# A change to a kernel

A Trainium2 kernel in Tile. Each change is traced through the code before it is run; then its result is given, and at the end why.

## The inputs

From the reference program:

~~~python
kernel_name = 'mk_seq_postln_d2_jaxref_r8_34c032'
~~~

The reference program's inputs, by name, type and shape:

~~~text
L0_attn_hidden_states: float32 [2, 512, 512]
L0_attn_Wq: float32 [4096, 512]
L0_attn_bq: float32 [4096]
L0_attn_Wk: float32 [1024, 512]
L0_attn_bk: float32 [1024]
L0_attn_Wv: float32 [1024, 512]
L0_attn_bv: float32 [1024]
L0_attn_Wo: float32 [512, 4096]
L0_attn_M: float32 [8, 128, 128]
L0_attn_z: float32 [8, 128]
L0_ffn_w_gate: float32 [1376, 512]
L0_ffn_w_up: float32 [1376, 512]
L0_ffn_w_down: float32 [512, 1376]
L1_attn_Wqkv: float32 [512, 384]
L1_attn_bqkv: float32 [384]
L1_attn_Wo: float32 [128, 512]
L1_attn_bo: float32 [512]
L1_ffn_w_gate: float32 [1376, 512]
L1_ffn_w_up: float32 [1376, 512]
L1_ffn_w_down: float32 [512, 1376]
~~~

## The kernel

This version passes the check below. Parts that the changes do not touch are left out, as marked.

~~~python
import math
from contextlib import ExitStack
import concourse.bass as bass
import concourse.tile as tile
from concourse import mybir
from concourse.bass import ts
from concourse.masks import make_identity
from concourse._compat import with_exitstack
F32 = mybir.dt.float32
F32R = mybir.dt.float32r
I32, I16, I8 = mybir.dt.int32, mybir.dt.int16, mybir.dt.int8
PE = mybir.EngineType.PE
AF = mybir.ActivationFunctionType
ALU = mybir.AluOpType
AX = mybir.AxisListType
PSUM = bass.MemoryType.PSUM
P = 128
B, S, HID = 2, 512, 512
NT = S // P
NK = HID // P
NH, G, D = 8, 4, 128
INTER = 1376
CHUNKS = [(i, min(P, INTER - i)) for i in range(0, INTER, P)]
GROUPS = [4, 4, 3]
LN_EPS = 1e-5
DEN_EPS = 1e-6
LAST = HID - 1
SQ = 32
LEAD = 6
LENT = 3
EARLY = 2
TOP12 = -4096
BELOW_HALF = 0.5 - 2.0**-13
@with_exitstack
def kernel_body(
    ctx: ExitStack,
    tc: tile.TileContext,
    x_in: bass.AP,
    wq_in: bass.AP,
    bq_in: bass.AP,
    wo0_in: bass.AP,
    m_in: bass.AP,
    z_in: bass.AP,
# ... lines 44 to 53 left out
):
    nc = tc.nc
    ctx.enter_context(tc.manual_schedule(engines={mybir.EngineType.Pool}))
    const = ctx.enter_context(tc.tile_pool(name="const", bufs=1))
    wffn = ctx.enter_context(tc.tile_pool(name="wffn", bufs=1))
    xp = ctx.enter_context(tc.tile_pool(name="xp", bufs=8))
    xtp = ctx.enter_context(tc.tile_pool(name="xtp", bufs=2))
    small = ctx.enter_context(tc.tile_pool(name="small", bufs=4))
    ps = ctx.enter_context(tc.tile_pool(name="ps", bufs=8, space=PSUM))
    ident = const.tile([P, P], F32, tag="ident", name="ident")
    ones = const.tile([P, P], F32, tag="ones", name="ones")
    wqkv = const.tile([P, NK, 3 * D], F32, tag="wqkv", name="wqkv")
    bv = const.tile([P, D], F32, tag="bv", name="bv")
    wo1 = const.tile([D, HID], F32, tag="wo1", name="wo1")
    bo = const.tile([P, HID], F32, tag="bo", name="bo")
    fill = const.tile([P, 16], F32, tag="fill", name="fill")
    nc.gpsimd.memset(fill[0:1, 0:1], 0.0)
    def psum(name):
        return ps.tile([P, 512], F32, tag="mm", name=name)
    xs = [[], []]
    def load_x(b, tiles=range(NT)):
        for t in tiles:
            x = xp.tile([P, HID], F32, tag="x", name=f"x_{b}_{t}")
            eng = nc.scalar if b == 0 and t == 1 else nc.sync
            eng.dma_start(x, x_in[b, ts(t, P), :])
            xs[b].append(x)
    load_x(0, range(2))
    bq = const.tile([D, NH], F32, tag="bq", name="bq")
    z = const.tile([D, NH], F32, tag="z", name="z")
    nc.vector.memset(ones, 1.0)
    make_identity(nc, ident)
    ln_eps = const.tile([P, 1], F32, tag="ln_eps", name="ln_eps")
    nc.vector.memset(ln_eps, LN_EPS)
    minus_half = const.tile([P, 1], F32, tag="minus_half", name="minus_half")
    nc.vector.memset(minus_half, -0.5)
    den_eps = const.tile([P, 1], F32, tag="den_eps", name="den_eps")
    nc.vector.memset(den_eps, DEN_EPS)
    below_half = const.tile([P, 1], F32, tag="below_half", name="below_half")
    nc.vector.memset(below_half, -BELOW_HALF)
    rise = psum("rise")
    for _ in range(8):
        nc.tensor.matmul(rise[:, :P], ones, ones, start=True, stop=True)
    copies = []
    def transposed(rows, name, in_turn=False):
        xt = xtp.tile([P, NK, S], F32, tag="xt", name=f"xt_{name}")
# ... lines 99 to 110 left out
    def layernorm_stats(row, name):
        st = small.tile([P, 6], F32, tag="st", name=f"st_{name}")
        taken[name] = nc.vector.bn_stats(st, row)
        mv = small.tile([P, 2], F32, tag="mv", name=f"mv_{name}", bufs=8)
        nc.vector.bn_aggr(mv, st)
        return root(mv, name)
    def root(mv, name):
        rstd = small.tile([P, 1], F32, tag="rstd", name=f"rstd_{name}", bufs=8)
        nc.gpsimd.tensor_tensor(rstd, mv[:, 1:2], ln_eps, ALU.add)
        nc.gpsimd.tensor_tensor(rstd, rstd, minus_half, ALU.pow)
        return mv, rstd
    def layernorm_apply(out, row, stats):
        mv, rstd = stats
        nc.vector.tensor_scalar(
            out, row, mv[:, 0:1], rstd, ALU.subtract, ALU.mult
        )
    def cut_to_12(y):
        yi = y.bitcast(I32)
        nc.vector.tensor_single_scalar(yi, yi, TOP12, ALU.bitwise_and)
    cut_off = {}
    def truncated_parts(pool, y, n, name):
        a = pool.tile([P, S], I8, tag="tr_a", name=f"ta_{name}")
        b = pool.tile([P, S], I16, tag="tr_b", name=f"tb_{name}")
        nc.scalar.activation(a[:n], y, AF.Relu, bias=below_half[:n])
        cut_off[name] = nc.scalar.activation(
            b[:n], y, AF.Relu, bias=below_half[:n], scale=-1.0
        )
        return a, b
    def largest(blocks, name):
        k = len(blocks)
        mx = small.tile([P, k], F32, tag=f"mx{k}", name=f"mx_{name}", bufs=1)
        for i, w in enumerate(blocks):
            nc.vector.reduce_max(mx[:, i : i + 1], w, AX.X)
        return mx
    def over_partitions(mx, name):
        k = mx.shape[-1]
        pm = psum(f"pmx_{name}")
        nc.tensor.transpose(pm[:k, :P], mx, ident)
        top = small.tile([k, 1], F32, tag=f"top{k}", name=f"top_{name}", bufs=1)
        nc.vector.reduce_max(top, pm[:k, :P], AX.X)
        dg = small.tile([k, k], F32, tag=f"dg{k}", name=f"dg_{name}", bufs=1)
        nc.vector.tensor_scalar_mul(dg, ident[:k, :k], top)
        return dg
    def scales(dg, name):
        k = dg.shape[-1]
        pb = psum(f"pbc_{name}")
        nc.tensor.matmul(pb[:, :k], ones[:k, :], dg, start=True, stop=True)
        sc = const.tile([P, k], F32, tag=f"sc_{name}", name=f"sc_{name}")
        nc.vector.tensor_scalar(sc, pb[:, :k], 1e-30, 3e38, ALU.max, ALU.min)
        inv = const.tile([P, k], F32, tag=f"inv_{name}", name=f"inv_{name}")
        nc.vector.reciprocal(inv, sc)
        return sc, inv
    def compare(junk, t, w, sc, count):
        nc.vector.scalar_tensor_tensor(
            junk, t, sc, w, ALU.mult, ALU.not_equal, accum_out=count
        )
    def total(counts, name):
        tot = small.tile([P, 1], F32, tag="tot", name=f"tot_{name}", bufs=1)
        nc.vector.reduce_sum(tot, counts, AX.X)
        return tot
    def verdict(tot, sc, name):
        k = sc.shape[-1]
        pf = psum(f"pf_{name}")
        nc.tensor.matmul(pf[:, :1], ones, tot, start=True, stop=True)
        yes = small.tile([P, 1], F32, tag="yes", name=f"yes_{name}", bufs=1)
        nc.vector.tensor_scalar(yes, pf[:, :1], 0.0, None, ALU.is_equal)
        no = small.tile([P, 1], F32, tag="no", name=f"no_{name}", bufs=1)
        nc.vector.tensor_scalar(no, pf[:, :1], 0.0, None, ALU.not_equal)
        both = const.tile([P, k + 1], F32, tag=f"eff_{name}", name=f"eff_{name}")
        flag = both[0:1, k : k + 1].bitcast(I32)
        nc.vector.tensor_copy(flag, yes[0:1, 0:1])
        eff = both[:, :k]
        nc.vector.tensor_scalar(eff, sc, yes, no, ALU.mult, ALU.add)
        return flag, eff
    def branch(flag):
        return nc.values_load(flag[0:1, 0:1], engines=[PE], min_val=0, max_val=1)
    def up_weights(gu_in, name, chunks=range(len(CHUNKS))):
        gus = []
        for c in chunks:
            i, n = CHUNKS[c]
            gu = wffn.tile([P, 2, NK, n], F32, tag=f"gu{c}", name=f"gu{name}_{c}")
            at = 2 * HID * i
            nc.sync.dma_start(
                gu.rearrange("p a k i -> p (a k i)"),
                gu_in[at : at + 2 * HID * n].rearrange("(p f) -> p f", p=P),
            )
            gus.append(gu)
        return gus
    def down_weights(wd_in, name):
        wds = []
        for c, (i, n) in enumerate(CHUNKS):
            wd = wdp.tile([P, HID], F32, tag=f"wd{c}", name=f"wd{name}_{c}")
            nc.sync.dma_start(wd[:n], wd_in[i : i + n, :])
            if n < P:
                nc.gpsimd.memset(wd[n:], 0.0)
            wds.append(wd)
        return wds
    def split(b, xt=None):
        hi = xtp.tile([P, NK, S], F32, tag="xt", name=f"xh_{b}").bitcast(F32R)
        los = [pair_tile(f"xl_{b}_{i}").bitcast(F32R) for i in range(2)]
        his = [hi[:, k, :] for k in range(NK)]
        los = [los[k // 2][:, k % 2, :] for k in range(NK)]
        def block(k):
            h, l = his[k], los[k]
            if xt is None:
                rows = psum(f"pt_f0{b}_{k}")
                for t in range(NT):
                    nc.tensor.transpose(rows[:, ts(t, P)], xs[b][t][:, ts(k, P)], ident)
            else:
                rows = xt[:, :, k, :]
                h, l = (u.rearrange("p (t q) -> p t q", t=NT) for u in (h, l))
            return (
                nc.scalar.copy(h, rows),
                nc.vector.tensor_sub(l, rows, h.bitcast(F32)),
            )
        return his + los, block
    def move_squares(squares, xt):
        src = squares.rearrange("p t (k i) -> p (t k) i", k=NK)
        dst = xt.rearrange("p t k i -> p (t k) i")
        for i in range(P // SQ):
            for j in range(P // SQ):
                eng = nc.gpsimd if i == j else nc.scalar if i == (j + 2) % 4 > 0 else nc.sync
                dma = eng.dma_start(dst[ts(j, SQ), :, ts(i, SQ)], src[ts(i, SQ), :, ts(j, SQ)])
                if eng is nc.sync:
                    last = dma
        return last
    wop = ctx.enter_context(tc.tile_pool(name="wop", bufs=6))
    def pair_tile(name):
        return wop.tile([P, 2, HID], F32, tag="wo", name=name)
    BIG = 4096.0
    UPPER = 1.0 - 2.0**-13
    def units(tile):
        return [tile[:, i, :] for i in range(tile.shape[1])]
    def exact_weights(w, parts):
        g, l, d = parts
        nc.scalar.activation(g, w, AF.Copy, scale=UPPER / BIG)
        nc.vector.scalar_tensor_tensor(l, g.bitcast(F32), -BIG, w, ALU.mult, ALU.add)
        nc.vector.tensor_sub(d, l.bitcast(F32), g.bitcast(F32))
    def upper_lower(src, h, m):
        return (
            nc.scalar.activation(h, src, AF.Copy, scale=UPPER),
            nc.vector.tensor_sub(m, src, h.bitcast(F32)),
        )
    def crossed(d, h, m):
        return nc.vector.scalar_tensor_tensor(
            d, m.bitcast(F32), -BIG, h.bitcast(F32), ALU.mult, ALU.add
        )
    def raise_main(p):
        return nc.scalar.activation(p, p, AF.Copy, scale=BIG + 1.0)
    wqp = ctx.enter_context(tc.tile_pool(name="wqp", bufs=4))
    def query_tile(name):
        return wqp.tile([P, 2, HID], F32, tag="wq", name=name)
    def ternary(eng, out, w, factor):
        if eng is nc.scalar:
            eng.activation(out, w, AF.Copy, scale=factor)
        else:
            eng.tensor_scalar(out, w, factor, None, ALU.mult)
    PAIRED = (LEAD - 2, LEAD - 1, len(CHUNKS) - 1)
    ts_up = {}
    def divided(c, a):
        n = CHUNKS[c][1]
        if c not in ts_up:
            t = (pair_tile if c in PAIRED else query_tile)(f"tu_{c}").bitcast(F32R)
            ts_up[c] = t.rearrange("p a (k i) -> p a k i", k=NK)
            if n < P:
                nc.gpsimd.memset(ts_up[c][:, :, :, n:].bitcast(F32), 0.0)
        t = ts_up[c][:, a, :, :n]
        ternary(nc.scalar, t, gus[c][:, a], inv_up[:, a : a + 1])
        return t
    n_first = 2 * LEAD
    counts = const.tile([P, 2 * len(CHUNKS)], F32, tag="counts", name="counts")
    counts_up = counts[:, :n_first], counts[:, n_first:]
    def compare_up(pool, c, a, t):
        n = CHUNKS[c][1]
        junk = pool.tile([P, NK, P], I8, tag="junk", name=f"junk_{c}_{a}", bufs=1)
        i = 2 * c + a
        compare(
            junk[:, :, :n], t.bitcast(F32), gus[c][:, a], sc_up[:, a : a + 1],
            counts[:, i : i + 1],
        )
    with tc.tile_pool(name="a0w", bufs=1) as a0w, tc.tile_pool(name="a0", bufs=2) as a0:
        wq = []
        for h in range(NH):
            if h % 2 == 0:
                two = query_tile(f"wq{h}").rearrange("p a (k d) -> p a k d", k=NK)
            w = two[:, h % 2]
            nc.sync.dma_start(w, wq_in[h])
            wq.append(w)
            if h == 0:
                load_x(0, range(2, NT))
            elif h == 1:
                nc.sync.dma_start(bq, bq_in)
                nc.sync.dma_start(z, z_in)
            elif h == 2:
                load_x(1)
        m = a0w.tile([D, NH, D], F32, tag="m", name="m")
        nc.sync.dma_start(m, m_in)
        wos = []
        for h in range(NH):
            halves = []
            if h == 6:
                gus = up_weights(gu0_in, "0", range(EARLY))
            for j in range(2):
                w = pair_tile(f"wo{h}_{j}")
                nc.sync.dma_start(w, wo0_in[h, :, ts(j, G // 2), :])
                halves.append(w)
            wos.append(halves)
        bqk = const.tile([D, 3], F32, tag="bqk", name="bqk")
        def late_loads():
            gus.extend(up_weights(gu0_in, "0", range(EARLY, len(CHUNKS))))
            nc.sync.dma_start(wqkv, wqkv_in.rearrange("(k p) f -> p k f", p=P))
            nc.sync.dma_start(bqk, bqk_in)
            nc.sync.dma_start(bv, bv_in.to_broadcast([P, D]))
            nc.sync.dma_start(wo1, wo1_in)
            nc.sync.dma_start(bo, bo_in.to_broadcast([P, HID]))
        hosts = [
            u
            for c in range(EARLY, len(CHUNKS))
            for u in units(
                wffn.tile(
                    [P, 2 * CHUNKS[c][1] // P, 512], F32R, tag=f"gu{c}", name=f"host_{c}"
                )
            )
        ]
        def host(n):
            got = hosts[:n]
            del hosts[:n]
            return got
        def single(tag, n, bufs):
            return [
                a0.tile([P, HID], F32R, tag=tag, name=f"host_{tag}{i}", bufs=bufs)
                for i in range(n)
            ]
        even = single("y", 3, 3)
        odd = single("t", 2, 2) + host(1)
        extra = single("wos", 3, 4)
        rooms_q = {1: even, 2: odd, 3: extra, 0: even, 4: odd, 5: even, 6: odd, 7: even}
        high0 = xtp.tile([P, NK, S], F32R, tag="xt", name="xh_a00")
        low0 = xtp.tile([P, NK, S], F32R, tag="xt", name="xl_a00")
        rows3 = [(units(high0), units(low0), host(NK)), tuple(host(NK) for _ in range(3))]
        raw = a0w.tile([P, NK, S], F32, tag="mw", name="xt_raw")
        lows = []
        def first_rows(t):
            pt = psum(f"pt_a00_{t}")
            for k in range(NK):
                done = nc.tensor.transpose(pt[:, ts(k, P)], xs[0][t][:, ts(k, P)], ident)
            pt = pt.rearrange("p (k t) -> p k t", k=NK)
            nc.scalar.copy(raw[:, :2, ts(t, P)], pt[:, :2])
            nc.vector.tensor_copy(raw[:, 2:, ts(t, P)], pt[:, 2:])
            lows.append(upper_lower(pt, high0[:, :, ts(t, P)], low0[:, :, ts(t, P)]))
            return done
        def first_queries():
            pq = psum("pq_0_0")
            done = first_rows(0)
            for t in range(NT):
                if t + 1 < NT:
                    with tc.issue_after(done.ins):
                        done = first_rows(t + 1)
                for k in range(NK):
                    with ExitStack() as tied:
                        if k == 0:
                            tied.enter_context(tc.issue_after(done.ins))
                        done = nc.tensor.matmul(
                            pq[:, ts(t, P)], wq[0][:, k, :], raw[:, k, ts(t, P)],
                            start=(k == 0), stop=(k == NK - 1),
                        )
            return pq
        def later_rows(k):
            pt = psum(f"pt_a01_{k}")
            for t in range(NT):
                nc.tensor.transpose(pt[:, ts(t, P)], xs[1][t][:, ts(k, P)], ident)
            h, m, d = (part[k] for part in rows3[1])
            upper_lower(pt, h, m)
            crossed(d, h, m)
        wq3 = {}
        def query_weights(h, behind=()):
            wq3[h] = rooms_q[h]
            with ExitStack() as tied:
                for step in behind:
                    tied.enter_context(tc.issue_after(step.ins))
                exact_weights(wq[h].rearrange("p k d -> p (k d)"), wq3[h])
        def passes(p, b, h, kinds, start):
            todo = [(wq3[h][i][:, ts(k, D)], rows3[b][i][k]) for i in kinds for k in range(NK)]
            for i, (w, x) in enumerate(todo):
                done = nc.tensor.matmul(
                    p, w, x, start=(start and i == 0), stop=(i == len(todo) - 1),
                    skip_group_check=not start,
                )
            return done
        def main_queries(b, h):
            pq = psum(f"pq_{b}_{h}")
            passes(pq, b, h, (0, 1), True)
            raise_main(pq)
            return b, h, pq
        def cross_queries(b, h, pq):
            if (b, h) != (0, 0):
                passes(pq, b, h, (2,), False)
            e = a0.tile([D, S], F32, tag="e", name=f"e_{b}_{h}")
            nc.scalar.activation(e, pq, AF.Exp, bias=bq[:, h : h + 1])
            r = a0.tile([D, S], F32, tag="r", name=f"r_{b}_{h}")
            nc.scalar.activation(r, pq, AF.Relu, bias=bq[:, h : h + 1])
            q = a0.tile([D, S], F32, tag="q", name=f"q_{b}_{h}", bufs=16)
            nc.vector.scalar_tensor_tensor(q, e, 1.0, r, ALU.min, ALU.add)
            qs[b][h] = q
        def turn_memory():
            for i in range(2):
                pt = psum(f"pt_m_{i}")
                for j in range(4):
                    nc.tensor.transpose(pt[:, ts(j, P)], m[:, 4 * i + j, :], ident)
                nc.scalar.copy(m[:, 4 * i : 4 * i + 4, :].rearrange("d h e -> d (h e)"), pt)
        def sum_weights(eng, h):
            w, w1 = wos[h]
            eng.tensor_add(w, w, w1)
            s = a0.tile([D, HID], F32, tag="wos", name=f"wos{h}", bufs=4)
            eng.tensor_add(s, w[:, 0, :], w[:, 1, :])
            wos[h] = s
        def fold(h):
            p = psum(f"pmw_{h}")
            nc.tensor.matmul(p, m[:, h, :], wos[h], start=True, stop=True)
            c = small.tile([P, 1], F32, tag="col", name=f"col_{h}", bufs=2)
            nc.scalar.mul(c, p[:, LAST:], -1.0)
            nc.scalar.activation(mw[:, h, :LAST], p[:, :LAST], AF.Identity, bias=c)
        def read(b, t, between):
            x = xs[b][t]
            ys, steps = [], []
            for h0 in range(0, NH, 4):
                four = []
                den = small.tile([P, 4], F32, tag="den", name=f"den_{b}_{t}_{h0}")
                for j in range(4):
                    po = psum(f"po0_{b}_{t}_{h0 + j}")
                    nc.tensor.matmul(
                        po, qs[b][h0 + j][:, ts(t, P)], mw[:, h0 + j, :],
                        start=True, stop=True,
                    )
                    nc.scalar.activation(
                        den[:, j : j + 1], po[:, LAST:], AF.Identity, bias=den_eps
                    )
                    four.append(po)
                nc.vector.reciprocal(den, den)
                for j in range(4):
                    d = den[:, j : j + 1]
                    if h0 + j < LENT:
                        y = a0.tile([P, HID], F32, tag="y", name=f"y_{b}_{t}_{j}", bufs=3)
                        nc.scalar.activation(
                            y[:, :LAST], four[j][:, :LAST], AF.Copy, scale=d
                        )
                        if ys:
                            nc.gpsimd.tensor_add(
                                ys[0][:, :LAST], ys[0][:, :LAST], y[:, :LAST]
                            )
                        ys.append(y)
                    else:
                        steps.append(nc.vector.scalar_tensor_tensor(
                            x[:, :LAST], four[j][:, :LAST], d, x[:, :LAST], ALU.mult, ALU.add
                        ))
            between(steps)
            if (b, t) == order[-1]:
                steps.append(nc.vector.tensor_add(x[:, :LAST], x[:, :LAST], ys[0][:, :LAST]))
            else:
                nc.gpsimd.tensor_add(x[:, :LAST], x[:, :LAST], ys[0][:, :LAST])
            return steps
        def check_up(c, a):
            n = CHUNKS[c][1]
            if c < LEAD:
                t = divided(c, a)
            else:
                t = a0.tile([P, NK * P], F32R, tag="t", name=f"t_{c}_{a}")
                t = t[:, : NK * n].rearrange("p (k i) -> p k i", k=NK)
                ternary(nc.scalar, t, gus[c][:, a], inv_up[:, a : a + 1])
            compare_up(a0, c, a, t)
        qs = [{}, {}]
        pq = first_queries()
        mw = a0w.tile([D, NH, HID], F32, tag="mw", name="mw")
        nc.gpsimd.tensor_copy(mw[:, :, LAST], z)
        query_weights(1, lows[1])
        items = [(0, 1), (0, 2), (0, 3), (1, 1), (1, 2), (1, 3), (1, 0)]
        items += [(b, h) for h in range(NH // 2, NH) for b in range(B)]
        held = (0, 0, pq)
        checks = [(c, a) for c in range(EARLY) for a in range(2)]
        for i, (b, h) in enumerate(items):
            begun = main_queries(b, h)
# ... lines 492 to 499 left out
            if i < 2:
                for k in range(2):
                    later_rows(2 * i + k)
            if i + 2 < len(items) and items[i + 2][1] not in wq3:
                query_weights(items[i + 2][1], [*lows[3], *made] if i == 0 else ())
            if i == 4:
                sum_weights(nc.gpsimd, 0)
                turn_memory()
                sum_weights(nc.vector, 1)
            elif i == 6:
                sum_weights(nc.vector, 2)
                sum_weights(nc.gpsimd, 3)
            elif i == 8:
                sum_weights(nc.vector, 4)
                sum_weights(nc.gpsimd, 5)
                fold(0)
                fold(1)
                mx_up = largest(
                    [gus[0][:, a].rearrange("p k i -> p (k i)") for a in range(2)], "up"
                )
            elif i == 9:
                top_up = over_partitions(mx_up, "up")
                fold(2)
            elif i == 10:
                sc_up, inv_up = scales(top_up, "up")
                fold(3)
                sum_weights(nc.vector, 6)
                sum_weights(nc.gpsimd, 7)
            elif i == 11:
                fold(4)
            elif i == 12:
                fold(5)
            elif i == 13:
                fold(6)
            if i > len(items) - 3:
                for _ in range(2):
                    check_up(*checks.pop(0))
        fold(7)
        cross_queries(*held)
        late_loads()
        order = [(b, t) for b in range(B) for t in range(NT)]
        checks += [(c, a) for c in range(EARLY, len(CHUNKS)) for a in range(2)]
        def norm_a0(i, steps):
            b, t = order[i]
            with tc.issue_after(steps[1].ins):
                stats = layernorm_stats(xs[b][t], f"a0{b}_{t}")
            with tc.issue_after(steps[-1].ins):
                mv, rstd = stats
                off = small.tile([P, 1], F32, tag="off", name=f"off_{i}")
                nc.vector.tensor_scalar(off, mv[:, 0:1], rstd, -1.0, ALU.mult, ALU.mult)
            nc.scalar.activation(xs[b][t], xs[b][t], AF.Identity, bias=off, scale=rstd)
        x2 = []
        def turn_squares(i):
            b, t = order[i]
            nc.vector.transpose(squares[:, t, :], xs[b][t])
        for i, (b, t) in enumerate(order):
            steps = read(b, t, lambda steps: norm_a0(i - 1, steps) if i else None)
            for _ in range((1, 2, 2, 3, 3, 2, 3, 2)[i]):
                check_up(*checks.pop(0))
            if i == 5:
                tot_up = total(counts_up[0], "up")
            elif i == 6:
                flag_up, eff_up = verdict(tot_up, sc_up, "up")
            if i == 5:
                parts, block = split(0)
                x2.append(parts)
                squares = xtp.tile([P, NT, HID], F32, tag="xt", name="squares")
# ... lines 567 to 573 left out
    fp = ctx.enter_context(tc.tile_pool(name="fp", bufs=2))
    def inter_tiles(name, dtype=F32):
        return [
            [
                fp.tile([P, n, S], dtype, tag=f"it{b}{g}", name=f"it_{name}{b}{g}", bufs=1)
                for g, n in enumerate(GROUPS)
            ]
            for b in range(B)
        ]
    xt1 = fp.tile([P, NT, NK, P], F32, tag="it11", name="xt_f01", bufs=1)
    moved = move_squares(squares, xt1)
    wdp = ctx.enter_context(tc.tile_pool(name="wdp", bufs=1))
    with tc.issue_after(moved.ins):
        wds = down_weights(wd0_in, "0")
    with tc.tile_pool(name="f0", bufs=2) as f0:
        factors = {}
        def decide(i, flag, eff):
            silu_scale = const.tile([P, 1], F32, tag=f"silu_scale{i}", name=f"silu_scale{i}")
            nc.vector.tensor_scalar(silu_scale, eff[:, 0:1], 1.0 / 128.0, None, ALU.mult)
            factors[i] = branch(flag), eff, silu_scale
        decide(0, flag_up, eff_up)
        inter = [[], []]
        its = inter_tiles("f0", F32R)
        for b in range(B):
            nc.gpsimd.memset(its[b][2][CHUNKS[-1][1] :, 2, :].bitcast(F32), 0.0)
        def up(b, c, behind=()):
            n = CHUNKS[c][1]
            t = ts_up[c]
            ternary_up, eff_up, silu_scale = factors[c >= LEAD]
            pp = [psum(f"pg_f0{b}_{c}"), psum(f"pu_f0{b}_{c}")]
            with tc.If(ternary_up > 0) as way:
                for a in range(2):
                    for i in range(2 * NK):
                        nc.tensor.matmul(
                            pp[a], t[:, a, i % NK, :], x2[b][i],
                            start=(i == 0), stop=(i == 2 * NK - 1),
                        )
            with way.Else():
                for a in range(2):
                    for i in range(2 * NK):
                        nc.tensor.matmul(
                            pp[a][:n], gus[c][:, a, i % NK, :],
                            x2[b][i].bitcast(F32),
                            start=(i == 0), stop=(i == 2 * NK - 1),
                        )
            sg = fp.tile([P, S], F32, tag="sg", name=f"sg_f0{b}_{c}")
            with ExitStack() as tied:
                for step in behind:
                    tied.enter_context(tc.issue_after(step.ins))
                nc.scalar.activation(sg[:n], pp[0][:n], AF.Silu, scale=silu_scale[:n])
                y = f0.tile([P, S], F32, tag="y", name=f"y_f0{b}_{c}")
                step = nc.vector.scalar_tensor_tensor(
                    y[:n], sg[:n], eff_up[:n, 1:2], pp[1][:n], ALU.mult, ALU.mult
                )
            cut_to_12(y[:n])
            ta, tb = truncated_parts(f0, y[:n], n, f"f0{b}_{c}")
            it = its[b][c // 4][:, c % 4]
            nc.vector.scalar_tensor_tensor(
                it[:n], tb[:n], 128.0, ta[:n], ALU.min, ALU.subtract
            )
            inter[b].append(it)
            for part in to_divide.get((b, c), ()):
                divided(*part)
            return step
# ... lines 638 to 640 left out
        counts_d = const.tile([P, len(CHUNKS)], F32, tag="counts_d", name="counts_d")
        nc.gpsimd.memset(counts_d, 0.0)
        td = []
        def check_down(c):
            if c % 2 == 0:
                pair = wffn.tile([P, 2, NK, P], F32, tag=f"gu{c // 2}", name=f"td_{c}")
                td.extend(pair[:, a].rearrange("p k i -> p (k i)") for a in range(2))
            ternary(nc.gpsimd, td[c].bitcast(F32R), wds[c], inv_d)
            junk = f0.tile([P, HID], I8, tag="tr_a", name=f"junk_d{c}")
            compare(junk, td[c], wds[c], sc_d, counts_d[:, c : c + 1])
        def down(b, t):
            pd = psum(f"pd_f0{b}_{t}")
            last = len(CHUNKS) - 1
            with tc.If(ternary_d > 0) as way:
                for c in range(len(CHUNKS)):
                    nc.tensor.matmul(
                        pd, inter[b][c][:, ts(t, P)], td[c].bitcast(F32R),
                        start=(c == 0), stop=(c == last),
                    )
            with way.Else():
                for c in range(len(CHUNKS)):
                    nc.tensor.matmul(
                        pd, inter[b][c][:, ts(t, P)].bitcast(F32), wds[c],
                        start=(c == 0), stop=(c == last),
                    )
            return pd
        pds, ys, stats, scaling = {}, {}, {}, {}
        def scaled(i):
            y = f0.tile([P, HID], F32, tag="y", name=f"yd_{i}")
            scaling[i] = nc.scalar.activation(y, pds[i], AF.Copy, scale=down_scale)
            cut_to_12(y)
            ys[i] = y
        def added(i, behind=(), late=()):
            b, t = order[i]
            with ExitStack() as tied:
                for step in behind:
                    tied.enter_context(tc.issue_after(step.ins))
                ta, tb = truncated_parts(f0, ys[i], P, f"d{i}")
            x = xs[b][t]
            nc.vector.scalar_tensor_tensor(x, tb, 128.0, x, ALU.min, ALU.subtract)
            with ExitStack() as tied:
                for step in late:
                    tied.enter_context(tc.issue_after(step.ins))
                taken[i] = nc.vector.scalar_tensor_tensor(x, x, -1.0, ta, ALU.mult, ALU.add)
            stats[i] = layernorm_stats(x, f"f0_{i}")
        def f0_down(i):
            if i < len(order):
                pds[i] = down(*order[i])
                scaled(i)
            if 0 <= i - 1 < len(order):
                added(i - 1)
            if 0 <= i - 2 < len(order):
                normed(i - 2)
        def normed(i):
            b, t = order[i]
            n = min(i + 1, len(order) - 1)
            with tc.issue_after(taken[n if t == NT - 1 else f"f0_{n}"].ins):
                layernorm_apply(xs[b][t], xs[b][t], stats[i])
        tot_up = total(counts_up[1], "up2")
        for c in range(LEAD - 2):
            up(0, c, [cut_off[f"f00_{c - 2}"]] if c > 1 else ())
            if c == 2:
                decide(1, *verdict(tot_up, sc_up, "up2"))
        parts, block = split(1, xt1)
        x2.append(parts)
        moved = [ins for k in range(NK) for ins in block(k)]
        for c in range(LEAD - 2, LEAD):
            up(0, c, moved)
        step = up(1, 0)
        with tc.issue_after(step.ins):
            mx_d = largest([wds[0]], "down")
        up(1, 1)
        last = len(CHUNKS) - 1
        for c in range(LEAD, last + 1):
            up(0, c)
            if c == LEAD:
                top_d = over_partitions(mx_d, "down")
            up(1, c - LEAD + 2)
            if c == LEAD:
                sc_d, inv_d = scales(top_d, "down")
            for i in range(2 * (c - LEAD), 2 * (c - LEAD) + 2):
                check_down(i)
        check_down(last)
        for c in range(last - LEAD + 3, last - 1):
            up(1, c)
        tot_d = total(counts_d, "down")
        flag_d, eff_d = verdict(tot_d, sc_d, "down")
        down_scale = const.tile([P, 1], F32, tag="down_scale", name="down_scale")
        nc.vector.tensor_scalar(down_scale, eff_d, -128.0, None, ALU.mult)
        up(1, last - 1)
        ternary_d = branch(flag_d)
        for i in range(2):
            f0_down(i)
        up(1, last, scaling.values())
        for i in range(2, len(order) - 2):
            f0_down(i)
# ... lines 737 to 746 left out
    def joined_weights(gu_in, c):
        i, n = CHUNKS[c]
        own = wffn.tile([P, 2 * NK * n], F32, tag=f"gu{c}", name=f"gu1_{c}")
        full, half = own[:, : NK * P], own[:, NK * P :]
        gate, up = (
            gu_in[2 * HID * i : 2 * HID * (i + n)]
            .rearrange("(p a k i) -> a p k i", p=P, a=2, k=NK)[a]
            for a in range(2)
        )
        first = full.rearrange("p (k i) -> p k i", k=NK)
        nc.sync.dma_start(first[:, :, :n], gate)
        nc.sync.dma_start(first[:, :, n:], up[:, :, P // 2 :])
        nc.sync.dma_start(half.rearrange("p (k i) -> p k i", k=NK), up[:, :, : P // 2])
        return full, half
    gus = up_weights(gu1_in, "1", range(6, len(CHUNKS) - 1))
    gus.append(joined_weights(gu1_in, len(CHUNKS) - 1))
    wds = down_weights(wd1_in, "1")
    gus = up_weights(gu1_in, "1", range(6)) + gus
    MAIN, CROSS = 1.0 + 1.0 / BIG, 1.0 / BIG
    cutp = ctx.enter_context(tc.tile_pool(name="cutp", bufs=2))
    def upper(h, src):
        return nc.scalar.activation(h, src, AF.Copy, scale=UPPER)
    def weight_upper(w, h, name):
        upper(h, w)
        big = cutp.tile([P, 512], F32, tag="big", name=f"big_{name}")
        nc.scalar.activation(big, w, AF.Copy, scale=BIG)
        return big
    def weight_parts(w, parts, name, big=None):
        h, l, d = parts
        if big is None:
            big = weight_upper(w, h, name)
        nc.vector.scalar_tensor_tensor(l, h.bitcast(F32), -BIG, big, ALU.mult, ALU.add)
        return nc.vector.tensor_sub(d, l.bitcast(F32), h.bitcast(F32))
    def row_parts(src, parts):
        h, l, d = parts
        upper(h, src)
        nc.vector.tensor_sub(l, src, h.bitcast(F32))
        return nc.vector.scalar_tensor_tensor(
            d, l.bitcast(F32), -BIG, h.bitcast(F32), ALU.mult, ALU.add
        )
    turn = [6, 7, 8, 9, 10, 0, 1, 2, 3, 4, 5]
    last = len(turn) - 1
    free = []
    up_parts = {}
    def take(n):
        got = free[:n]
        del free[:n]
        return got
    def split_up(j, room, bigs=(None, None)):
# ... lines 796 to 810 left out
        own = wffn.tile([P, 2 * n // P, 512], F32R, tag=f"gu{c}", name=f"ugu_{c}")
# ... lines 812 to 817 left out
    def table(func, behind):
        with tc.issue_after(behind.ins):
            warm = small.tile([1, 1], F32, tag="warm", name=f"warm_{func.name}", bufs=1)
            nc.scalar.activation(warm, ln_eps[0:1], func)
# ... lines 822 to 864 left out
    def scores(b):
        qt, kt, _ = qkv[b]
        got = []
        for t in range(NT):
            p = psum(f"psc_{b}_{t}")
            nc.tensor.matmul(p, qt[:, ts(t, P)], kt, start=True, stop=True)
            got.append((p, small.tile([P, 1], F32, tag="mx", name=f"mx_{b}_{t}", bufs=8)))
        def maxima(tiles):
            for t in tiles:
                p, mx = got[t]
                nc.vector.reduce_max(mx, p, AX.X)
                done = nc.vector.tensor_scalar_mul(mx, mx, -scale)
            return done
        return got, maxima
    def exponentials(b, got, behind={}):
        sums = small.tile([P, NT], F32, tag="sums", name=f"sums_{b}")
# ... lines 881 to 899 left out
    for b in range(B):
        for t in range(NT):
            nc.gpsimd.tensor_add(xs[b][t], xs[b][t], bo)
    pt0 = transposed(probs[0][0], "p0")
    with tc.issue_after(copies[-3].ins):
        scaled_max = maxima([NT - 1])
    moved = exponentials(1, got1, {1: copies[-4], 2: copies[-2]})
    table(AF.Silu, moved)
    with tc.issue_after(scaled_max.ins):
        done = split_up(2, room2, bigs2)
    with tc.issue_after(done.ins):
        for _, sums in probs:
            nc.vector.reciprocal(sums, sums)
    ots = []
    ot2 = query_tile("ot")
    def values(b, pt, cuts):
        ot = ot2[:, b, :]
        w = S // cuts
        for i in range(cuts):
            po = psum(f"pot_{b}_{i}")
            for k in range(NT):
                nc.tensor.matmul(
                    po[:, :w], qkv[b][2][:, k, :], pt[:, k, ts(i, w)],
                    start=(k == 0), stop=(k == NT - 1),
                )
            (nc.vector.tensor_copy if b else nc.scalar.copy)(ot[:, ts(i, w)], po[:, :w])
        ots.append(ot)
    def scalar_norm(x, stats, name):
        mv, rstd = stats
        off = small.tile([P, 1], F32, tag="off", name=f"off1_{name}")
        nc.gpsimd.tensor_scalar(off, mv[:, 0:1], rstd, -1.0, ALU.mult, ALU.mult)
        nc.scalar.activation(x, x, AF.Identity, bias=off, scale=rstd)
    def output(b, t):
        p = psum(f"po1_{b}_{t}")
        nc.tensor.matmul(p, ots[b][:, ts(t, P)], wo1, start=True, stop=True)
        return p
    def attended(b, t, p):
        x = xs[b][t]
        nc.vector.scalar_tensor_tensor(
            x, p, probs[b][1][:, t : t + 1], x, ALU.mult, ALU.add
        )
    def norm_a1(b, t):
        x = xs[b][t]
        scalar_norm(x, layernorm_stats(x, f"a1{b}_{t}"), f"a1{b}_{t}")
    def rows_room(b, name):
        if b == 0:
            tiles = [
                wop.tile([P, 2, 512], F32R, tag="wo", name=f"{name}_{i}") for i in range(6)
            ]
        else:
            tiles = [
                xtp.tile([P, NK, S], F32R, tag="xt", name=f"{name}_{i}") for i in range(2)
            ] + [wqp.tile([P, 2, 512], F32R, tag="wq", name=f"{name}_{i}") for i in range(2, 4)]
        return [u for t in tiles for u in units(t)]
    def split_rows(b, room, behind=None):
        parts, pts = [], []
        def turn(k):
            pt = psum(f"pt_f1{b}_{k}")
            with ExitStack() as tied:
                if behind and k:
                    tied.enter_context(tc.issue_after(pts[k - 1][1].ins))
                for t in range(NT):
                    turned = nc.tensor.transpose(
                        pt[:, ts(t, P)], xs[b][t][:, ts(k, P)], ident
                    )
            pts.append((pt, turned))
        if behind:
            for k in range(NK):
                turn(k)
            with tc.issue_after(pts[-1][1].ins):
                p = behind[0]()
        for k in range(NK):
# ... lines 972 to 975 left out
            if behind and k == 0:
                with tc.issue_after(done.ins):
                    behind[1](p)
        return parts, done
    values(0, pt0, 1)
    pt1 = transposed(probs[1][0], "p1")
    for t in range(NT):
        attended(0, t, output(0, t))
        norm_a1(0, t)
    values(1, pt1, 2)
    for t in range(NT - 1):
        attended(1, t, output(1, t))
# ... lines 988 to 994 left out
    for t in range(NT):
        with tc.issue_after(done.ins):
            stats1.append(layernorm_stats(xs[1][t], f"a11_{t}"))
    for t in range(NT):
        with tc.issue_after(taken["a11_3"].ins):
            layernorm_apply(xs[1][t], xs[1][t], stats1[t])
    evicted = [fp.tile([P, S], F32, tag="sg", name=f"ev_{i}") for i in range(2)]
    for i in range(2):
        evicted += units(query_tile(f"ev_q{i}"))
    def products(b, j, a):
        h, l, d = (u.rearrange("p (k i) -> p k i", k=NK) for u in up_parts[j, a])
        pc, pm = psum(f"pc_{b}_{j}_{a}"), psum(f"pm_{b}_{j}_{a}")
        passes = [
            [(w[:, k], x3[b][k][i], (pm, pm, pc)[i]) for i, w in enumerate((h, l, d))]
            for k in range(NK)
        ]
        return pc, pm, passes
# ... lines 1012 to 1017 left out
        for _, _, p in todo:
# ... lines 1019 to 1025 left out
    def sum_up(pc, pm):
        ev = evicted.pop(0)
        evicted.append(ev)
        nc.scalar.activation(ev, pc, AF.Copy, scale=CROSS)
        nc.vector.scalar_tensor_tensor(ev, pm, MAIN, ev, ALU.mult, ALU.add)
        return ev
# ... lines 1032 to 1047 left out
    its = {}
    def up1(b, j):
        n = CHUNKS[turn[j]][1]
        g = j // 4
        if (b, g) not in its:
            its[b, g] = fp.tile(
# ... lines 1054 to 1071 left out
    def split_down():
        c = turn[len(down_parts)]
        parts = take(3)
        weight_parts(wds[c], parts, f"wd{c}")
        down_parts.append(parts)
        free.append(wdp.tile([P, 512], F32R, tag=f"wd{c}", name=f"uwd_{c}"))
    def split_tile(b, t):
        got = []
        for g, k in enumerate(GROUPS):
            room = take(3)
            src = its[b, g][:, :, ts(t, P)]
            parts = [u[:, : k * P].rearrange("p (k i) -> p k i", k=k) for u in room]
            row_parts(src, parts)
            got.append((room, parts))
        return got
    def down1(b, t, got, cuts):
        x = xs[b][t]
        w = HID // cuts
        st = small.tile([P, cuts, 6], F32, tag=f"st{cuts}", name=f"st_{b}_{t}")
# ... lines 1091 to 1109 left out
        mv = small.tile([P, 2], F32, tag="mv", name=f"mv_f1_{b}_{t}", bufs=8)
# ... lines 1111 to 1114 left out
        else:
            rstd = small.tile([P, 1], F32, tag="rstd", name=f"rstd_f1_{b}_{t}", bufs=8)
# ... lines 1117 to 1123 left out
        for room, _ in got:
            free.extend(room)
    free.extend(units(const.tile([P, 3, 512], F32R, tag="wqkv", name="u_wqkv")))
    for tag in ("wo1", "bo"):
        free.append(const.tile([P, 512], F32R, tag=tag, name=f"u_{tag}"))
# ... lines 1129 to 1133 left out
        before, moved = moved, up1(b, j)
# ... lines 1135 to 1158 left out
    for i, (b, t) in enumerate(order):
        down1(b, t, quarters[i], 2 if i == len(order) - 1 else 1)
        if i + 2 < len(order):
            quarters.append(split_tile(*order[i + 2]))
def _gate_up(gate, up):
    import numpy as np
    both = np.stack([gate, up]).reshape(2, INTER, NK, P)
    return np.concatenate(
        [both[:, i : i + n].transpose(3, 0, 2, 1).reshape(-1) for i, n in CHUNKS]
    )
def kernel(**inputs):
# ... lines 1170 to 1193 left out
    for name, a in laid.items():
        a = np.ascontiguousarray(a)
        arrays[f"in_{name}"] = a
        args.append(
            nc.dram_tensor(
# ... lines 1199 to 1201 left out
    args.append(nc.dram_tensor("out_0", (B, S, HID), F32, kind="ExternalOutput").ap())
# ... lines 1203 to 1207 left out
~~~

## The check

Each version is built for the chip and then run in the instruction-level simulator with its race detector on. The run must end, and the outputs must be finite and agree with the reference within bounds. A version can fail by a data race, a semaphore race, a deadlock, NaN or inf, wrong values, a read of memory that it has not written, or a refusal by the build. The simulator fills memory that was never written with NaN and refuses most reads of bytes that still belong to an earlier tile. Tile gives a tile its slot at its first write; tiles of one tag take their slots in the order in which the code first writes them, while other ready work may be reordered; a deadlock over slots is found when the kernel is built.

## Change 1, to the kernel above

~~~diff
--- before.py
+++ after.py
@@ -28,7 +28,7 @@
 SQ = 32
 LEAD = 6
 LENT = 3
-EARLY = 2
+EARLY = 4
 TOP12 = -4096
 BELOW_HALF = 0.5 - 2.0**-13
 @with_exitstack
@@ -234,9 +234,11 @@
                 if eng is nc.sync:
                     last = dma
         return last
-    wop = ctx.enter_context(tc.tile_pool(name="wop", bufs=6))
+    wop = ctx.enter_context(tc.tile_pool(name="wop", bufs=4))
     def pair_tile(name):
         return wop.tile([P, 2, HID], F32, tag="wo", name=name)
+    def spare_tile(name, dtype=F32):
+        return wop.tile([P, 2, HID], dtype, tag="wx", name=name, bufs=2)
     BIG = 4096.0
     UPPER = 1.0 - 2.0**-13
     def units(tile):
@@ -270,7 +272,7 @@
     def divided(c, a):
         n = CHUNKS[c][1]
         if c not in ts_up:
-            t = (pair_tile if c in PAIRED else query_tile)(f"tu_{c}").bitcast(F32R)
+            t = (spare_tile if c in PAIRED else query_tile)(f"tu_{c}").bitcast(F32R)
             ts_up[c] = t.rearrange("p a (k i) -> p a k i", k=NK)
             if n < P:
                 nc.gpsimd.memset(ts_up[c][:, :, :, n:].bitcast(F32), 0.0)
@@ -280,12 +282,11 @@
     n_first = 2 * LEAD
     counts = const.tile([P, 2 * len(CHUNKS)], F32, tag="counts", name="counts")
     counts_up = counts[:, :n_first], counts[:, n_first:]
-    def compare_up(pool, c, a, t):
+    def compare_up(c, a, t, junk):
         n = CHUNKS[c][1]
-        junk = pool.tile([P, NK, P], I8, tag="junk", name=f"junk_{c}_{a}", bufs=1)
         i = 2 * c + a
         compare(
-            junk[:, :, :n], t.bitcast(F32), gus[c][:, a], sc_up[:, a : a + 1],
+            junk[:, : NK * n].rearrange("p (k i) -> p k i", k=NK), t.bitcast(F32), gus[c][:, a], sc_up[:, a : a + 1],
             counts[:, i : i + 1],
         )
     with tc.tile_pool(name="a0w", bufs=1) as a0w, tc.tile_pool(name="a0", bufs=2) as a0:
@@ -307,14 +308,11 @@
         nc.sync.dma_start(m, m_in)
         wos = []
         for h in range(NH):
-            halves = []
-            if h == 6:
+            if h == 4:
                 gus = up_weights(gu0_in, "0", range(EARLY))
-            for j in range(2):
-                w = pair_tile(f"wo{h}_{j}")
-                nc.sync.dma_start(w, wo0_in[h, :, ts(j, G // 2), :])
-                halves.append(w)
-            wos.append(halves)
+            w = pair_tile(f"wo{h}")
+            nc.sync.dma_start(w, wo0_in[h, :, : G // 2, :])
+            wos.append(w)
         bqk = const.tile([D, 3], F32, tag="bqk", name="bqk")
         def late_loads():
             gus.extend(up_weights(gu0_in, "0", range(EARLY, len(CHUNKS))))
@@ -342,6 +340,7 @@
                 for i in range(n)
             ]
         even = single("y", 3, 3)
+        hosts[:0] = [u for i in range(2) for u in units(spare_tile(f"host_x{i}", F32R))]
         odd = single("t", 2, 2) + host(1)
         extra = single("wos", 3, 4)
         rooms_q = {1: even, 2: odd, 3: extra, 0: even, 4: odd, 5: even, 6: odd, 7: even}
@@ -405,12 +404,11 @@
         def cross_queries(b, h, pq):
             if (b, h) != (0, 0):
                 passes(pq, b, h, (2,), False)
-            e = a0.tile([D, S], F32, tag="e", name=f"e_{b}_{h}")
-            nc.scalar.activation(e, pq, AF.Exp, bias=bq[:, h : h + 1])
             r = a0.tile([D, S], F32, tag="r", name=f"r_{b}_{h}")
             nc.scalar.activation(r, pq, AF.Relu, bias=bq[:, h : h + 1])
+            nc.scalar.activation(pq, pq, AF.Exp, bias=bq[:, h : h + 1])
             q = a0.tile([D, S], F32, tag="q", name=f"q_{b}_{h}", bufs=16)
-            nc.vector.scalar_tensor_tensor(q, e, 1.0, r, ALU.min, ALU.add)
+            nc.vector.scalar_tensor_tensor(q, pq, 1.0, r, ALU.min, ALU.add)
             qs[b][h] = q
         def turn_memory():
             for i in range(2):
@@ -419,8 +417,7 @@
                     nc.tensor.transpose(pt[:, ts(j, P)], m[:, 4 * i + j, :], ident)
                 nc.scalar.copy(m[:, 4 * i : 4 * i + 4, :].rearrange("d h e -> d (h e)"), pt)
         def sum_weights(eng, h):
-            w, w1 = wos[h]
-            eng.tensor_add(w, w, w1)
+            w = wos[h]
             s = a0.tile([D, HID], F32, tag="wos", name=f"wos{h}", bufs=4)
             eng.tensor_add(s, w[:, 0, :], w[:, 1, :])
             wos[h] = s
@@ -477,11 +474,15 @@
                 t = a0.tile([P, NK * P], F32R, tag="t", name=f"t_{c}_{a}")
                 t = t[:, : NK * n].rearrange("p (k i) -> p k i", k=NK)
                 ternary(nc.scalar, t, gus[c][:, a], inv_up[:, a : a + 1])
-            compare_up(a0, c, a, t)
+            junk = a0.tile([P, NK * P], I8, tag="junk", name=f"junk_{c}_{a}", bufs=1)
+            compare_up(c, a, t, junk)
         qs = [{}, {}]
         pq = first_queries()
         mw = a0w.tile([D, NH, HID], F32, tag="mw", name="mw")
-        nc.gpsimd.tensor_copy(mw[:, :, LAST], z)
+        for h in range(NH):
+            nc.gpsimd.dma_start(wos[h], wo0_in[h, :, G // 2 :, :], accum_op=ALU.add)
+            if h == 0:
+                nc.gpsimd.tensor_copy(mw[:, :, LAST], z)
         query_weights(1, lows[1])
         items = [(0, 1), (0, 2), (0, 3), (1, 1), (1, 2), (1, 3), (1, 0)]
         items += [(b, h) for h in range(NH // 2, NH) for b in range(B)]
@@ -503,35 +504,20 @@
             if i + 2 < len(items) and items[i + 2][1] not in wq3:
                 query_weights(items[i + 2][1], [*lows[3], *made] if i == 0 else ())
             if i == 4:
-                sum_weights(nc.gpsimd, 0)
                 turn_memory()
-                sum_weights(nc.vector, 1)
-            elif i == 6:
-                sum_weights(nc.vector, 2)
-                sum_weights(nc.gpsimd, 3)
-            elif i == 8:
-                sum_weights(nc.vector, 4)
-                sum_weights(nc.gpsimd, 5)
-                fold(0)
-                fold(1)
+            if 4 <= i < 12:
+                sum_weights(nc.vector, i - 4)
+            if 6 <= i < 13:
+                fold(i - 6)
+            if i == 7:
                 mx_up = largest(
                     [gus[0][:, a].rearrange("p k i -> p (k i)") for a in range(2)], "up"
                 )
+            elif i == 8:
+                top_up = over_partitions(mx_up, "up")
             elif i == 9:
-                top_up = over_partitions(mx_up, "up")
-                fold(2)
-            elif i == 10:
                 sc_up, inv_up = scales(top_up, "up")
-                fold(3)
-                sum_weights(nc.vector, 6)
-                sum_weights(nc.gpsimd, 7)
-            elif i == 11:
-                fold(4)
-            elif i == 12:
-                fold(5)
-            elif i == 13:
-                fold(6)
-            if i > len(items) - 3:
+            elif 10 <= i < 14:
                 for _ in range(2):
                     check_up(*checks.pop(0))
         fold(7)
@@ -554,7 +540,7 @@
             nc.vector.transpose(squares[:, t, :], xs[b][t])
         for i, (b, t) in enumerate(order):
             steps = read(b, t, lambda steps: norm_a0(i - 1, steps) if i else None)
-            for _ in range((1, 2, 2, 3, 3, 2, 3, 2)[i]):
+            for _ in range((0, 1, 1, 1, 1, 1, 1, 0)[i]):
                 check_up(*checks.pop(0))
             if i == 5:
                 tot_up = total(counts_up[0], "up")
@@ -696,26 +682,39 @@
             n = min(i + 1, len(order) - 1)
             with tc.issue_after(taken[n if t == NT - 1 else f"f0_{n}"].ins):
                 layernorm_apply(xs[b][t], xs[b][t], stats[i])
-        tot_up = total(counts_up[1], "up2")
+        def check_late():
+            c, a = checks.pop(0)
+            n = CHUNKS[c][1]
+            t = its[1][2][:, len(checks) % 2, : NK * n].rearrange("p (k i) -> p k i", k=NK)
+            with tc.issue_after(list(cut_off.values())[-1].ins):
+                ternary(nc.scalar, t, gus[c][:, a], inv_up[:, a : a + 1])
+            compare_up(c, a, t, f0.tile([P, S], I8, tag="tr_a", name=f"junk_{c}_{a}"))
         for c in range(LEAD - 2):
             up(0, c, [cut_off[f"f00_{c - 2}"]] if c > 1 else ())
-            if c == 2:
-                decide(1, *verdict(tot_up, sc_up, "up2"))
+            if c:
+                check_late()
         parts, block = split(1, xt1)
         x2.append(parts)
         moved = [ins for k in range(NK) for ins in block(k)]
         for c in range(LEAD - 2, LEAD):
             up(0, c, moved)
-        step = up(1, 0)
+            check_late()
+        for c in range(2):
+            step = up(1, c)
+            check_late()
+        tot_up = total(counts_up[1], "up2")
+        verdict_up = verdict(tot_up, sc_up, "up2")
         with tc.issue_after(step.ins):
             mx_d = largest([wds[0]], "down")
-        up(1, 1)
+        up(1, 2)
+        decide(1, *verdict_up)
         last = len(CHUNKS) - 1
         for c in range(LEAD, last + 1):
             up(0, c)
             if c == LEAD:
                 top_d = over_partitions(mx_d, "down")
-            up(1, c - LEAD + 2)
+            if c < last:
+                up(1, c - LEAD + 3)
             if c == LEAD:
                 sc_d, inv_d = scales(top_d, "down")
             for i in range(2 * (c - LEAD), 2 * (c - LEAD) + 2):
@@ -944,8 +943,8 @@
     def rows_room(b, name):
         if b == 0:
             tiles = [
-                wop.tile([P, 2, 512], F32R, tag="wo", name=f"{name}_{i}") for i in range(6)
-            ]
+                wop.tile([P, 2, 512], F32R, tag="wo", name=f"{name}_{i}") for i in range(4)
+            ] + [spare_tile(f"{name}_{i}", F32R) for i in range(4, 6)]
         else:
             tiles = [
                 xtp.tile([P, NK, S], F32R, tag="xt", name=f"{name}_{i}") for i in range(2)
~~~

### Trace

1. The hunks in order.
- `EARLY` goes 2→4: it sets the ranges of `up_weights`, `late_loads`, `hosts` and `checks`.
- `wop` goes from 6 slots to 4 of tag "wo", plus `spare_tile` with 2 slots of tag "wx".
- `divided` takes `spare_tile` for c in PAIRED = (4, 5, 10).
- `compare_up` takes `junk` from its caller.
- Each head has one "wo" tile instead of two.
- Two spare tiles (4 units) are put in front of `hosts`.
- `cross_queries` does Exp in place in PSUM and drops tag "e".
- `sum_weights` drops its first add, and eight accumulating DMAs on `nc.gpsimd` replace it.
- The item loop has a new schedule for sums, folds, scales and checks.
- The per-row check tuple becomes (0,1,1,1,1,1,1,0).
- `check_late` is new and uses `its[1][2]`; the second verdict moves later and the `up(1, ·)` order shifts.
- `rows_room` takes 4 "wo" tiles plus 2 "wx" tiles.

2. Space. Each "wo" or "wx" tile is 2·512·4 = 4096 bytes per partition. The old total is 6·4096; the new one is 4·4096 + 2·4096, the same. Tag "e" frees 2·2048. Nothing grows.

3. Are there enough host units? Chunks 4..9 give 2 each (12). Chunk 10 has n = 96, and 2·96//128 = 1, so the sum is 13. The two spare tiles add 4, giving 17. Demand is `host(1)` + `host(NK)` + three times `host(NK)` = 1+4+12 = 17. The counts agree.

4. "wx" turnover. host_x0 and host_x1 hold one query part and parts of `rows3[0][2]`, last used around (0, 7), item 13. The item loop checks only c = 0..3, which use `query_tile`, so `tu_4` is first written in the row loop, after `cross_queries(*held)`. `tu_10` takes the slot that `tu_4` gives up after `up(1, 4)`, now called at c = 7 and before `up(0, 10)` at c = 10. The table `to_divide` is left out, but `up(1, 4)` has only moved earlier than its former place at c = 8. No cycle shows.

5. `query_tile` for tu_0..tu_3 at i = 10..13. The slots come from the wq pairs (0,1), (2,3), (4,5), (6,7). The last is read by `query_weights(7)` at i = 11, since item 13 is (0, 7). `tu_3` is written at i = 13, after that read.

6. Can the Pool queue lock up? It is manually scheduled, so accumulate h = 4 stands in order and waits for the load of wo4. That load waits for the slot of wo0, freed by `sum_weights(nc.vector, 0)` at i = 4, which needs accumulate 0 only. Accumulates 5, 6 and 7 need sums 1, 2 and 3. Those take "wos" slots from `extra`, free after head 3's products at (1, 3), i = 5 and 6. None of the printed Vector and PE work for that uses a later Pool instruction. The `mw[:, :, LAST]` copy sits right after accumulate 0, before any blocking one. Sum 4 at i = 8 needs fold(0), at i = 6. The chain moves forward.

7. Accumulate legality and value. The Trainium skill's DMA page ties per-element accumulation to SWDGE (GpSimd), and this is issued there. Both sides are F32, [128, 2, 512]. The same page warns that an accumulate beside another access of its bytes loses data without a semaphore wait. Here Tile tracks load → accumulate → `eng.tensor_add(s, w[:, 0, :], w[:, 1, :])` on one tile. The sum of the four groups is unchanged apart from rounding.

8. In-place Exp. `r` reads `pq` first, then Exp overwrites it, then `scalar_tensor_tensor(q, pq, 1.0, r, ...)` has one PSUM input and one SBUF input. That is legal for VectorE, and same-bank accesses are serialized.

9. Is every check still performed? There are 11 chunks × 2 = 22 columns in `counts`. The old count: 4 initial checks, popped at i = 13 and 14; then 18 added and 1+2+2+3+3+2+3+2 = 18 popped. So no omitted line pops a check.
The new count: 8 initial, and `elif 10 <= i < 14` pops 2·4 = 8. Then `range(EARLY, len(CHUNKS))` adds 7·2 = 14. The row tuple pops 6: (4,0), (4,1), (5,0), (5,1), (6,0), (6,1). Eight remain, (7,0)..(10,1).

10. First verdict. `total(counts_up[0])` at row i = 5 reads columns 0..11. By row 4 the four checks of chunks 4 and 5 are popped, so all twelve columns are written.

11. Late checks. `for c in range(LEAD - 2)` with `if c:` gives c = 1, 2, 3: three calls, for (7,0), (7,1), (8,0). `range(LEAD - 2, LEAD)` gives two: (8,1), (9,0). `for c in range(2)` gives two: (9,1), (10,0). The total is seven against eight remaining. The check (10,1), with i = 2·10+1 = 21, is never popped.

12. Does another line write `counts[:, 21]`? The allocation `counts = const.tile([P, 2 * len(CHUNKS)], ...)` has no memset, unlike `counts_d`, which has one. The only printed writer is `compare` through `counts[:, i : i + 1]`. The omitted lines are unchanged and cannot name the new `check_late`; formerly all 22 columns came from checks. Then `tot_up = total(counts_up[1], "up2")` does `reduce_sum` over columns 12..21, reading column 21 unwritten. `counts` lives in a pool with bufs=1 under its own tag, so no earlier tile filled those bytes.

13. What follows if the read is let through? NaN goes into `tot` and the ones-matmul `pf`. `is_equal` would plausibly give 0 and `not_equal` 1, so the unscaled branch might still yield finite outputs. The read itself remains a fault under the check, whichever branch is taken.

14. Other `check_late` accesses. `t` is in `its[1][2]` at index 0 or 1, at most 512 wide; the memset rows are at index 2. `up(1, 8)` and `up(1, 9)` write indices 0 and 1 much later and are tracked. `cut_off` is not empty at the first call. `junk` is [P, S] I8, the same shape as other "tr_a" tiles. `factors[1]` is set by `decide(1, *verdict_up)` before `up(0, 6)`.

15. The `up(1, ·)` order: 0, 1, 2, then 3..6 at c = 6..9, then `range(7, 9)`, then 9 and 10. Each chunk appears once.

16. Weighing. Slots, accumulates and PSUM reuse close. The one certain fault, on every schedule, is column 21 of `counts` read by the second total without a writer. It should show as a read of never-written memory. The nearest alternative is a report of the NaN that this read brings in.

Verdict before the run: it reads memory that it has not written, or goes out of bounds (chance of passing: 6 in 100).

### Result

The version read memory that it had not written, or went out of bounds.

~~~text
RuntimeError: Attempt to read data for sbuf tensor counts_117 (id: 21) accessed memory that's partially uninitialized
~~~

## Trying a fix

Steps 11 and 12 found this fault. The message's `counts_117` is `counts`, partially uninitialized in column 21, which `total(counts_up[1], "up2")` reads. An eighth `check_late` call before that total would write it; dropping `if c:` adds it after `up(0, 0)`, where `cut_off` already holds an entry.

~~~diff
--- before.py
+++ after.py
@@ -692,6 +692,5 @@
         for c in range(LEAD - 2):
             up(0, c, [cut_off[f"f00_{c - 2}"]] if c > 1 else ())
-            if c:
-                check_late()
+            check_late()
         parts, block = split(1, xt1)
         x2.append(parts)
~~~

The late calls become 4 + 2 + 2 = 8 for eight remaining pairs, so (7,0) to (10,1) fill columns 14 to 21 before the total. Indices into `its[1][2]` still alternate and no tile grows. The new risk is one more "tr_a" tile between `up(0, 0)` and `up(0, 1)`, a pattern already repeated after later chunks. A fault in the later phases may still have been hidden, but a pass is likely. Chance of passing: 88 in 100.

The patched version passed the check.

The run confirms that the eighth late check closes the fault in the simulator; the patched version was not run on a chip. It cures the fault, since the comparison for (10, 1) now runs and writes its column. It gives up the check-free gap between `up(0, 0)` and `up(0, 1)` that `if c:` left. The run does not prove each hunk of the change alone.

## Why change 1 failed

The rule comes from the check: an instruction such as this `reduce_sum` may read only bytes that were written before it. `counts` has no memset, so each column of `counts_up[1]` depends on its own `compare`. Before the change, the row tuple popped all 18 entries added after the item loop, which left no column without a writer.

On a chip (not run) the sum would take whatever bytes lie in column 21, and the verdict would rest on them. By the code a non-zero or NaN total gives `yes` 0 and `no` 1, the unscaled `Else` path. A zero there passes chunk 10's second half unchecked. Whether an output would be wrong is therefore unclear.

The trace in hindsight. Step 11 decided it, with step 12 on the missing writer. Steps 9 and 10 hold when recounted: eight entries remain after the rows, and columns 0 to 11 are written before the first total, so the message fits the second. Step 4 rested partly on the left-out `to_divide` table. Step 13's path after the read was not run, because the simulator stopped at the read. The patched version keeps the slot turnover, the accumulating DMAs and the in-place `Exp`, so those doubts are settled for the simulator only.

To carry over. When a change spreads queued checks over new call sites, add up entries queued and entries popped, and match them to every column that the later reduction reads, above all where the buffer has no memset.
